# A change to a kernel

A Trainium2 kernel in Tile for eight cores. Each change is traced through the code before it is run; then its result is given, and at the end why.

## The inputs

From the reference program:

~~~python
kernel_name = 'mk_adj_preln_d1_adj_r2_3ef6f4'
~~~

The reference program's inputs, by name, type and shape, before any split over the cores:

~~~text
x: bfloat16 [2048, 512]
adj: bfloat16 [2048, 2048]
L0_gnn_W1: bfloat16 [512, 64]
L0_gnn_W2: bfloat16 [64, 64]
L0_gnn_W3: bfloat16 [512, 64]
L0_gnn_U1_0: bfloat16 [512, 512]
L0_gnn_U1_1: bfloat16 [512, 512]
L0_gnn_U2_0: bfloat16 [512, 512]
L0_gnn_U2_1: bfloat16 [512, 512]
L0_gnn_gamma: bfloat16 [512]
L0_gnn_beta: bfloat16 [512]
~~~

## The kernel

This version passes the check below.

~~~python
import math
from concourse import mybir
from concourse.masks import make_identity
F32 = mybir.dt.float32
BF16 = mybir.dt.bfloat16
ALU = mybir.AluOpType
ACTF = mybir.ActivationFunctionType
AX = mybir.AxisListType
N = 2048
D = 512
DA = 64
EPS = 1e-5
NIT = 10
ND = 1280
FLOOR = 0.0999 / N
GROUPS = [list(range(8))]
def input_shard_spec():
    rows = (("core_a", "core_b", "hbm"), None)
    return {"x": rows, "adj": rows}
def kernel(tc, ins, outs):
    nc = tc.nc
    x, adj, out = ins["x"], ins["adj"], outs[0]
    V, S, G, T = nc.vector, nc.scalar, nc.gpsimd, nc.tensor
    SYNC = mybir.DependencyInfo(mybir.DependencyClass.Sync, mybir.DependencyReason.DATA)
    with (
        tc.sbuf_pool(name="const", bufs=1) as cp,
        tc.sbuf_pool(name="work", bufs=2) as wp,
        tc.psum_pool(name="psL", bufs=3) as psL,
        tc.psum_pool(name="psT", bufs=2) as psT,
        tc.manual_schedule(engines={mybir.EngineType.PE}),
    ):
        def acc_tile(shape):
            return psL.tile(shape, F32, name="pl")
        S.preload_act_table_set("natural_log_exp_and_others")
        x_sb = cp.tile([128, 2, D], BF16, name="x_sb")
        for t in range(2):
            nc.sync.dma_start(out=x_sb[:, t, :], in_=x[t * 128 : (t + 1) * 128, :])
        W1 = cp.tile([128, 4, DA], BF16, name="W1")
        WKQ = cp.tile([128, 4, 2 * DA], BF16, name="WKQ")
        W2 = cp.tile([DA, DA], BF16, name="W2")
        nc.sync.dma_start(out=WKQ[:, :, :DA], in_=ins["L0_gnn_W3"][:, :].rearrange("(k p) m -> p k m", p=128))
        nc.sync.dma_start(out=W1[:], in_=ins["L0_gnn_W1"][:, :].rearrange("(k p) m -> p k m", p=128))
        nc.sync.dma_start(out=W2[:], in_=ins["L0_gnn_W2"][:, :])
        adj_sb = cp.tile([128, 2, N], BF16, name="adj_sb")
        for t in range(2):
            nc.sync.dma_start(out=adj_sb[:, t, :], in_=adj[t * 128 : (t + 1) * 128, :])
        gam = cp.tile([128, D], BF16, name="gam")
        bet = cp.tile([128, D], BF16, name="bet")
        ident = cp.tile([128, 128], BF16, name="ident")
        make_identity(nc, ident[:])
        eps_t = cp.tile([128, 1], F32, name="eps_t")
        G.memset(eps_t[:], EPS)
        warm_src = cp.tile([128, 512], BF16, name="warm_src")
        V.memset(warm_src[:], 0.0)
        cup = cp.tile([128, NIT + 1], F32, name="cup")
        cdn = cp.tile([128, NIT + 1], F32, name="cdn")
        for n in range(NIT):
            G.memset(cup[:, n : n + 1], -(0.5 ** (n + 1)))
            G.memset(cdn[:, n : n + 1], 0.5 ** (n + 1))
        G.memset(cup[:, NIT : NIT + 1], 0.0)
        G.memset(cdn[:, NIT : NIT + 1], 0.5 ** NIT)
        ones = cp.tile([128, 1], BF16, name="ones")
        G.memset(ones[:], 1.0)
        def warm(src, count, wid=512):
            pt = psT.tile([128, 512], F32, name="pt")
            for _ in range(count):
                T.matmul(pt[:, :wid], lhsT=src[:, :128], rhs=src[:, :wid], start=True, stop=True)
        def ln_stats(src, tag):
            st = wp.tile([128, 6], F32, name="st_" + tag)
            V.bn_stats(out=st[:], in_=src)
            mv = wp.tile([128, 2], F32, name="mv_" + tag)
            V.bn_aggr(out=mv[:], in_=st[:])
            rstd = wp.tile([128, 1], F32, name="rstd_" + tag)
            S.activation(out=rstd[:], in_=mv[:, 1:2], func=ACTF.Ln, bias=eps_t[:], scale=1.0)
            S.activation(out=rstd[:], in_=rstd[:], func=ACTF.Exp, scale=-0.5)
            return mv, rstd
        warm(warm_src, 9)
        w1t = cp.tile([DA, 4, 128], BF16, name="w1t")
        pw = psT.tile([DA, 4, 128], BF16, name="pt")
        for k in range(4):
            T.transpose(pw[:, k, :], W1[:, k, :], ident[:])
        V.tensor_copy(out=w1t[:], in_=pw[:])
        h = cp.tile([128, 2, D], BF16, name="h")
        for t in range(2):
            mv, rstd = ln_stats(x_sb[:, t, :], "a")
            hn = wp.tile([128, D], BF16, name="hn")
            V.tensor_scalar(out=hn[:], in0=x_sb[:, t, :], scalar1=mv[:, 0:1], scalar2=rstd[:], op0=ALU.subtract, op1=ALU.mult)
            V.tensor_scalar(out=h[:, t, :], in0=hn[:], scalar1=0.0, scalar2=None, op0=ALU.max)
        def transp(src2, name, engs):
            dst = cp.tile([128, 4, 256], BF16, name=name)
            for t in range(2):
                pt = psT.tile([128, 4, 128], BF16, name="pt")
                for k in range(4):
                    T.transpose(pt[:, k, :], src2[:, t, k * 128 : (k + 1) * 128], ident[:])
                copy(engs[t], dst[:, :, t * 128 : (t + 1) * 128], pt[:])
            return dst
        def copy(eng, dst, src):
            if eng == "v":
                V.tensor_copy(out=dst, in_=src)
            else:
                S.activation(out=dst, in_=src, func=ACTF.Copy)
        def gather(dst, src, pat):
            with tc.collective(replica_groups=GROUPS, shared_outs=[dst], sems=1) as cc:
                (recv,) = cc.sems
                inc = cc.remote_dma_broadcast_einops(dst, src, remote_sem=recv, repeat=pat)
                cc.wait_inc(recv, inc, acquire=[dst])
        def logits(KT, qt):
            res = []
            for t in range(2):
                halves = []
                for c in range(2):
                    pl = acc_tile([128, 1024])
                    for b in range(2):
                        T.matmul(pl[:, b * 512 : (b + 1) * 512], lhsT=qt[:, t * 128 : (t + 1) * 128],
                                 rhs=KT[:, 4 * c + 2 * b : 4 * c + 2 * b + 2, :], start=True, stop=True)
                    halves.append(pl)
                res.append(halves)
            return res
        def search_prep(lg, tag):
            P = cp.tile([128, 2, N], BF16, name="P" + tag)
            st = []
            for t in range(2):
                a, b = lg[t]
                mx = wp.tile([128, 2], F32, name="mx")
                V.reduce_max(out=mx[:, 0:1], in_=a[:], axis=AX.X)
                first = V.reduce_max(out=mx[:, 1:2], in_=b[:], axis=AX.X)
                if t == 0:
                    search_prep.first = first
                nm = wp.tile([128, 1], F32, name="nm")
                V.tensor_scalar(out=nm[:], in0=mx[:, 0:1], scalar1=mx[:, 1:2], scalar2=-1.0, op0=ALU.max, op1=ALU.mult)
                ss = wp.tile([128, 3], F32, name="ss")
                S.activation(out=P[:, t, :1024], in_=a[:], func=ACTF.Exp, bias=nm[:], scale=1.0, accum_out=ss[:, 0:1])
                S.activation(out=P[:, t, ND:], in_=b[:, ND - 1024 :], func=ACTF.Exp, bias=nm[:], scale=1.0, accum_out=ss[:, 1:2])
                S.activation(out=P[:, t, 1024:ND], in_=b[:, : ND - 1024], func=ACTF.Exp, bias=nm[:], scale=1.0, accum_out=ss[:, 2:3])
                stot = wp.tile([128, 1], F32, name="stot")
                V.reduce_sum(out=stot[:], in_=ss[:], axis=AX.X)
                w = wp.tile([128, 1], F32, name="w")
                S.activation(out=w[:], in_=stot[:], func=ACTF.Ln, scale=FLOOR)
                up = wp.tile([128, NIT + 1], F32, name="up")
                dn = wp.tile([128, NIT + 1], F32, name="dn")
                S.activation(out=dn[:], in_=cdn[:], func=ACTF.Exp, scale=w[:])
                S.activation(out=up[:], in_=cup[:], func=ACTF.Exp, scale=w[:])
                co = wp.tile([128, 3], F32, name="co")
                G.memset(co[:, 0:1], 2.0)
                G.memset(co[:, 1:2], -1.0)
                V.tensor_copy(out=co[:, 2:3], in_=dn[:, 0:1])
                lim = wp.tile([128, 1], F32, name="lim")
                V.tensor_scalar(out=lim[:], in0=stot[:], scalar1=0.2, scalar2=ss[:, 1:2], op0=ALU.mult, op1=ALU.subtract)
                df = wp.tile([128, NIT + 1], F32, name="df")
                V.tensor_tensor(out=df[:], in0=up[:], in1=dn[:], op=ALU.subtract)
                st.append((P[:, t, :], dn, df, co, lim))
            return st
        def search_iter(s, n):
            P, dn, df, co, lim = s
            th = co[:, 2:3]
            acc = wp.tile([128, 3], F32, name="acc")
            jv = wp.tile([128, ND], BF16, name="jv")
            ja = wp.tile([128, N - ND], BF16, name="ja")
            V.scalar_tensor_tensor(out=jv[:], in0=P[:, :ND], scalar=th, in1=P[:, :ND],
                                   op0=ALU.is_lt, op1=ALU.mult, accum_out=acc[:, 0:1])
            S.activation(out=ja[:], in_=P[:, ND:], func=ACTF.Abs, bias=th, scale=-1.0, accum_out=acc[:, 1:2])
            S.activation(out=ja[:], in_=P[:, ND:], func=ACTF.Sign, bias=th, scale=-1.0, accum_out=acc[:, 2:3])
            j3 = wp.tile([128, 3], F32, name="j3")
            w2 = wp.tile([128, 1], F32, name="w2")
            V.scalar_tensor_tensor(out=j3[:], in0=acc[:], scalar=1.0, in1=co[:], op0=ALU.mult, op1=ALU.mult, accum_out=w2[:])
            q = wp.tile([128, 1], F32, name="q")
            V.tensor_scalar(out=q[:], in0=w2[:], scalar1=lim[:], scalar2=df[:, n + 1 : n + 2], op0=ALU.is_le, op1=ALU.mult)
            V.scalar_tensor_tensor(out=th, in0=q[:], scalar=dn[:, n + 1 : n + 2], in1=th, op0=ALU.add, op1=ALU.mult)
            return ja
        def search(st):
            last = None
            for n in range(NIT):
                for t in range(2):
                    last = search_iter(st[t], n)
                    if n == NIT - 3 or n == NIT - 2 or (n == NIT - 1 and t == 0):
                        warm(last, 7)
        def mask(s, key):
            P, dn, df, co, lim = s
            rw = wp.tile([128, 5], F32, name="rw")
            A = wp.tile([128, N], BF16, name="A")
            for c in range(4):
                sl = slice(c * 512, (c + 1) * 512)
                V.scalar_tensor_tensor(out=A[:, sl], in0=P[:, sl], scalar=co[:, 2:3], in1=P[:, sl],
                                       op0=ALU.is_ge, op1=ALU.mult, accum_out=rw[:, c : c + 1])
            ri = cp.tile([128, 1], F32, name="ri" + key)
            V.reduce_sum(out=rw[:, 4:5], in_=rw[:, 0:4], axis=AX.X)
            V.reciprocal(out=ri[:], in_=rw[:, 4:5])
            return A, ri
        def to_cols(A, AT, t, engs):
            for b in range(4):
                pt = psT.tile([128, 4, 128], BF16, name="pt")
                for k in range(4):
                    j = b * 4 + k
                    T.transpose(pt[:, k, :], A[:, j * 128 : (j + 1) * 128], ident[:])
                copy(engs[b], AT[:, b * 4 : b * 4 + 4, t * 128 : (t + 1) * 128], pt[:])
        def rows_mm(po, AT, t, X, js, first=0, last=15):
            for j in js:
                T.matmul(po[:], lhsT=AT[:, j, t * 128 : (t + 1) * 128], rhs=X[:, j, :], start=(j == first), stop=(j == last))
        hT = transp(h, "hT", "vs")
        pw2 = acc_tile([128, 4, DA])
        def proj(lo, eng):
            dst = cp.tile([DA, 256], BF16, name="pj%d" % lo)
            pk = acc_tile([DA, 256])
            for k in range(4):
                T.matmul(pk[:], lhsT=WKQ[:, k, lo : lo + DA], rhs=hT[:, k, :], start=(k == 0), stop=(k == 3))
            copy(eng, dst[:], pk[:])
            return dst
        kt = proj(0, "v")
        KT0 = cp.tile([DA, 8, 256], BF16, name="KT0")
        gather(KT0[:], kt[:], "R p f -> S p R f")
        for k in range(4):
            T.matmul(pw2[:, k, :], lhsT=w1t[:, k, :], rhs=W2[:], start=True, stop=True)
        V.tensor_copy(out=WKQ[:, :, DA:], in_=pw2[:])
        qt = proj(DA, "v")
        warm(warm_src, 4)
        st0 = search_prep(logits(KT0, qt), "0")
        U = {}
        late = []
        for nm in ("U1_1", "U2_1", "U1_0", "U2_0"):
            U[nm] = cp.tile([128, 4, D], BF16, name=nm)
            late.append(nc.sync.dma_start(out=U[nm][:], in_=ins["L0_gnn_" + nm][:, :].rearrange("(k p) m -> p k m", p=128)))
        late.append(nc.sync.dma_start(out=gam[:], in_=ins["L0_gnn_gamma"][:].unsqueeze(0).to_broadcast([128, D])))
        late.append(nc.sync.dma_start(out=bet[:], in_=ins["L0_gnn_beta"][:].unsqueeze(0).to_broadcast([128, D])))
        for i in late:
            tc.add_manual_dep(i.ins, search_prep.first.ins.name, SYNC, reason="keep the queues free for the key exchange")
        kq = cp.tile([128, 2, 128], BF16, name="kq")
        for t in range(2):
            pk = acc_tile([128, 128])
            for k in range(4):
                T.matmul(pk[:], lhsT=hT[:, k, t * 128 : (t + 1) * 128], rhs=WKQ[:, k, :], start=(k == 0), stop=(k == 3))
            copy("s", kq[:, t, :], pk[:])
        hF = cp.tile([128, 16, D], BF16, name="hF")
        gather(hF[:], h[:], "R p t d -> S p (R t) d")
        kqF = cp.tile([128, 16, 128], BF16, name="kqF")
        gather(kqF[:], kq[:], "R p t d -> S p (R t) d")
        adjT = cp.tile([128, 16, 256], BF16, name="adjT")
        rs = cp.tile([128, 2], F32, name="rs")
        def adj_prep():
            for t in range(2):
                for b in range(4):
                    pt = psT.tile([128, 4, 128], BF16, name="pt")
                    for k in range(4):
                        j = b * 4 + k
                        T.transpose(pt[:, k, :], adj_sb[:, t, j * 128 : (j + 1) * 128], ident[:])
                    copy("s", adjT[:, b * 4 : b * 4 + 4, t * 128 : (t + 1) * 128], pt[:])
            for t in range(2):
                pr = acc_tile([128, 1])
                for j in range(16):
                    T.matmul(pr[:], lhsT=adjT[:, j, t * 128 : (t + 1) * 128], rhs=ones[:], start=(j == 0), stop=(j == 15))
                V.tensor_scalar(out=rs[:, t : t + 1], in0=pr[:], scalar1=1.0, scalar2=1e-12, op0=ALU.add, op1=ALU.max)
            V.reciprocal(out=rs[:], in_=rs[:])
        def adj_mm(Xown, Xfull, t):
            po = acc_tile([128, D])
            T.matmul(po[:], lhsT=ident[:], rhs=Xown[:, t, :], start=True, stop=False)
            rows_mm(po, adjT, t, Xfull, range(16), first=-1)
            return po
        def r_hop():
            adj_prep()
            Xf1 = cp.tile([128, 2, D], BF16, name="Xf1")
            for t in range(2):
                po = adj_mm(h, hF, t)
                S.activation(out=Xf1[:, t, :], in_=po[:], func=ACTF.Copy, scale=rs[:, t : t + 1])
            Xf1T = transp(Xf1, "Xf1T", "vv")
            wv = cp.tile([128, 2, D], BF16, name="wv")
            for t in range(2):
                po = acc_tile([128, D])
                for k in range(4):
                    T.matmul(po[:], lhsT=Xf1T[:, k, t * 128 : (t + 1) * 128], rhs=U["U1_1"][:, k, :], start=(k == 0), stop=(k == 3))
                copy("s", wv[:, t, :], po[:])
            wF = cp.tile([128, 16, D], BF16, name="wF")
            gather(wF[:], wv[:], "R p t d -> S p (R t) d")
            return Xf1T, wv, wF
        p0 = tc.tile_snap_priority()
        Xf1T, wv, wF = r_hop()
        span = tc.tile_snap_priority() - p0
        with tc.high_priority(offset=span):
            search(st0)
        AT0 = cp.tile([128, 16, 256], BF16, name="AT0")
        kt1 = cp.tile([DA, 256], BF16, name="kt1")
        qt1 = cp.tile([DA, 256], BF16, name="qt1")
        Am, ri0 = zip(*[mask(st0[t], "0%d" % t) for t in range(2)])
        def kq_rows(t):
            pk = acc_tile([128, 128])
            rows_mm(pk, AT0, t, kqF, range(16))
            kq1 = wp.tile([128, 128], BF16, name="kq1")
            V.tensor_scalar(out=kq1[:], in0=pk[:], scalar1=ri0[t][:], scalar2=None, op0=ALU.mult)
            return kq1
        def kq_cols(kq1, t):
            pt = psT.tile([DA, 2, 128], BF16, name="pt")
            T.transpose(pt[:, 0, :], kq1[:, :DA], ident[:])
            T.transpose(pt[:, 1, :], kq1[:, DA:], ident[:])
            copy("v", kt1[:, t * 128 : (t + 1) * 128], pt[:, 0, :])
            copy("s", qt1[:, t * 128 : (t + 1) * 128], pt[:, 1, :])
        to_cols(Am[0], AT0, 0, "ssss")
        a = kq_rows(0)
        to_cols(Am[1], AT0, 1, "svsv")
        kq_cols(a, 0)
        a = kq_rows(1)
        kq_cols(a, 1)
        KT1 = cp.tile([DA, 8, 256], BF16, name="KT1")
        gather(KT1[:], kt1[:], "R p f -> S p R f")
        warm(warm_src, 7)
        st1 = search_prep(logits(KT1, qt1), "1")
        base = cp.tile([128, 2, D], F32, name="base")
        xb = cp.tile([128, 2, D], F32, name="xb")
        vv = cp.tile([128, 2, D], BF16, name="vv")
        vF = cp.tile([128, 16, D], BF16, name="vF")
        def a_hop():
            Xa1 = cp.tile([128, 2, D], BF16, name="Xa1")
            for t in range(2):
                po = acc_tile([128, D])
                rows_mm(po, AT0, t, hF, range(16))
                S.activation(out=Xa1[:, t, :], in_=po[:], func=ACTF.Copy, scale=ri0[t][:])
            Xa1T = transp(Xa1, "Xa1T", "vv")
            for t in range(2):
                po = acc_tile([128, D])
                for k in range(4):
                    T.matmul(po[:], lhsT=Xa1T[:, k, t * 128 : (t + 1) * 128], rhs=U["U2_1"][:, k, :], start=(k == 0), stop=(k == 3))
                copy("s", vv[:, t, :], po[:])
            gather(vF[:], vv[:], "R p t d -> S p (R t) d")
            for t in range(2):
                G.tensor_tensor(out=xb[:, t, :], in0=x_sb[:, t, :], in1=bet[:], op=ALU.add)
                po = acc_tile([128, D])
                T.matmul(po[:], lhsT=ident[:], rhs=h[:, t, :], start=True, stop=False)
                for k in range(4):
                    T.matmul(po[:], lhsT=Xf1T[:, k, t * 128 : (t + 1) * 128], rhs=U["U1_0"][:, k, :], start=False, stop=False)
                for k in range(4):
                    T.matmul(po[:], lhsT=Xa1T[:, k, t * 128 : (t + 1) * 128], rhs=U["U2_0"][:, k, :], start=False, stop=(k == 3))
                copy("s", base[:, t, :], po[:])
                po = adj_mm(wv, wF, t)
                V.scalar_tensor_tensor(out=base[:, t, :], in0=po[:], scalar=rs[:, t : t + 1], in1=base[:, t, :], op0=ALU.mult, op1=ALU.add)
        p0 = tc.tile_snap_priority()
        a_hop()
        span = tc.tile_snap_priority() - p0
        with tc.high_priority(offset=span):
            search(st1)
        AT1 = cp.tile([128, 16, 256], BF16, name="AT1")
        Am, ri1 = zip(*[mask(st1[t], "1%d" % t) for t in range(2)])
        po0, po1 = acc_tile([128, D]), acc_tile([128, D])
        to_cols(Am[0], AT1, 0, "ssss")
        rows_mm(po0, AT1, 0, vF, range(12))
        to_cols(Am[1], AT1, 1, "svsv")
        rows_mm(po0, AT1, 0, vF, range(12, 16))
        rows_mm(po1, AT1, 1, vF, range(16))
        for t, po in enumerate((po0, po1)):
            y = wp.tile([128, D], F32, name="y")
            V.scalar_tensor_tensor(out=y[:], in0=po[:], scalar=ri1[t][:], in1=base[:, t, :], op0=ALU.mult, op1=ALU.add)
            mv, rstd = ln_stats(y[:], "b")
            V.scalar_tensor_tensor(out=y[:], in0=y[:], scalar=mv[:, 0:1], in1=gam[:], op0=ALU.subtract, op1=ALU.mult)
            o_sb = cp.tile([128, D], BF16, name="o%d" % t)
            V.scalar_tensor_tensor(out=o_sb[:], in0=y[:], scalar=rstd[:], in1=xb[:, t, :], op0=ALU.mult, op1=ALU.add)
            oF = cp.tile([128, 8, D], BF16, name="oF%d" % t)
            gather(oF[:], o_sb[:], "R p d -> S p R d")
            nc.sync.dma_start(out=out[:, :].rearrange("(r t p) d -> p t r d", t=2, p=128)[:, t], in_=oF[:])
~~~

## The check

Each version is built for the chip and then run in the instruction-level simulator with its race detector on. The run must end, and the outputs must be finite and agree with the reference within bounds. A version can fail by a data race, a semaphore race, a deadlock, NaN or inf, wrong values, a read of memory that it has not written, or a refusal by the build. The simulator fills memory that was never written with NaN and refuses most reads of bytes that still belong to an earlier tile. Tile gives a tile its slot at its first write; tiles of one tag take their slots in the order in which the code first writes them, while other ready work may be reordered; a deadlock over slots is found when the kernel is built.

## Change 1, to the kernel above

~~~diff
--- before.py
+++ after.py
@@ -11,7 +11,7 @@
 DA = 64
 EPS = 1e-5
 NIT = 10
-ND = 1280
+ND = 1344
 FLOOR = 0.0999 / N
 GROUPS = [list(range(8))]
 def input_shard_spec():
@@ -164,8 +164,8 @@
             w2 = wp.tile([128, 1], F32, name="w2")
             V.scalar_tensor_tensor(out=j3[:], in0=acc[:], scalar=1.0, in1=co[:], op0=ALU.mult, op1=ALU.mult, accum_out=w2[:])
             q = wp.tile([128, 1], F32, name="q")
-            V.tensor_scalar(out=q[:], in0=w2[:], scalar1=lim[:], scalar2=df[:, n + 1 : n + 2], op0=ALU.is_le, op1=ALU.mult)
-            V.scalar_tensor_tensor(out=th, in0=q[:], scalar=dn[:, n + 1 : n + 2], in1=th, op0=ALU.add, op1=ALU.mult)
+            G.tensor_scalar(out=q[:], in0=w2[:], scalar1=lim[:], scalar2=df[:, n + 1 : n + 2], op0=ALU.is_le, op1=ALU.mult)
+            G.scalar_tensor_tensor(out=th, in0=q[:], scalar=dn[:, n + 1 : n + 2], in1=th, op0=ALU.add, op1=ALU.mult)
             return ja
         def search(st):
             last = None
~~~

### Trace

1. The hunks in order.
 - Hunk 1: `ND = 1280` becomes 1344. It touches the column split of `P` in `search_prep`, the tiles `jv` (`[128, ND]`) and `ja` (`[128, N - ND]`), and two of the three Exp slices.
 - Hunk 2: in `search_iter`, the `tensor_scalar` writing `q` and the `scalar_tensor_tensor` writing `th = co[:, 2:3]` move from `V` to `G`. They touch `q`, `w2`, `lim`, `df`, `dn`, `co`, all SBUF `wp` tiles. No tag, shape or pool changes.

2. Slices with ND = 1344. `P[:, t, :1024]` takes `a`, 1024 wide. `P[:, t, ND:]` is 2048 - 1344 = 704 wide, and `b[:, ND - 1024 :]` is `b[:, 320:]`, 1024 - 320 = 704. `P[:, t, 1024:ND]` is 320, and `b[:, : 320]` is 320. The three cover 0..2047 once each. In the search, `jv` is 1344 against `P[:, :1344]`, and `ja` is 704 against `P[:, 1344:]`. All shapes agree.

3. Does the threshold formula hide the old 1280? With w = N - ND, the Abs pass gives the sum of |th - p| and the Sign pass gives (#below - #above). Write B for the sum of p below th in the tail, and Q for the tail total `ss[:, 1:2]`. Sum |th - p| = th·(#below - #above) - B + (Q - B). The dot product with `co` = (2, -1, th) gives 2·acc0 - (th·s + Q - 2B) + th·s = 2·(acc0 + B) - Q. The limit is `lim = 0.2*stot - ss[:, 1:2]`, so the test is (total below) <= 0.1·stot. No width enters, and `ss[:, 1:2]` is still accumulated over `P[:, t, ND:]`. The split is free; only rounding moves.

4. Space. `jv` grows by 64 bf16 = 128 bytes and `ja` shrinks by 128 bytes; each has 2 bufs, so the sum is unchanged.

5. Operand legality on GpSimd. `q`, `w2`, `lim`, `df`, `dn` and `co` all come from `wp`, an SBUF pool, so the ban on GpSimd access to PSUM is not met. `lim[:]`, `df[:, n+1:n+2]` and `dn[:, n+1:n+2]` are `[128, 1]` fp32 scalars. Index n + 1 reaches 10 at n = 9, inside NIT + 1 = 11 columns. Neither moved instruction has an accumulator output.

6. Does GpSimd have these two instructions? The kernel uses `G.memset` and `G.tensor_tensor`. `tensor_scalar` is an elementwise form with two scalars. `scalar_tensor_tensor` on GpSimd is seen nowhere else in this kernel, and the Trainium skill lists tensor_copy, memset, tensor_tensor and iota on GpSimd without saying that a fused form is excluded. No printed line decides this; it remains a risk of a build refusal.

7. Arithmetic. `is_le` gives 1 or 0, times df gives up - dn or 0; then (q + dn)·th is up·th or dn·th. The same fp32 operation order applies, so values are unchanged if the engine performs these ops on fp32.

8. Ordering. Is `th` safe when GpSimd writes it in place? Readers in trip n: the `V.scalar_tensor_tensor` on `jv`, two ACT passes with `bias=th`, and the `j3` multiply reading `co[:]`. The writer in G comes after `q`, which depends on `w2`, which depends on `acc` from both engines. The ACT passes finish before `j3`. The next trip's V and S reads are RAW on G. Tile tracks these dependencies and emits the semaphores; only PE is in `manual_schedule`. The two G instructions are neighbours through `q`: the skill warns that consecutive Pool instructions do not form a barrier between cores when one reads partitions another core wrote. Here each partition reads its own `q[p]`, the same core's slice. That warning does not apply, and Tile also tracks q.

9. Slots. Each of `q`, `w2`, `acc`, `j3` has 2 bufs and is first written in order t0, t1, t0, t1. At trip (n, t) a `q` slot is reused from (n - 1, t), whose last reader is the G `th` write. That write precedes trip (n, t)'s `th` reads, hence its `q`. No cycle. `co`, `dn`, `df`, `lim` hold two slots, one per t; `search_prep` for "1" comes after the `mask(st0[t])` reads.

10. GpSimd queue order. Could a G instruction block ahead of the search? Other G work includes `co` memsets and `xb` adds in `a_hop`, which depend on `x_sb` and `bet`, long loaded. The gathers' issuing queue is not printed; if they share Pool, a trigger waits on its source, such as `wv` or `vv`, none of which needs `st` of the same search. So no cycle appears from these. The shared SBUF port with V delays, but does not deadlock.

11. First reads after the move: `co[:, 2:3]` is first written by `V.tensor_copy` from `dn`, before G reads it; `co[:, 0:2]` by G memsets. `mask` reads `co[:, 2:3]` on V after the final G write, a tracked RAW.

12. Weighing. Split, formula, slots and ordering close. The riskiest new access is the in-place `th` write on G read by V and S, closed by the dependence through `w2` and tracked tile accesses. The one open matter is step 6: refusal of `G.scalar_tensor_tensor`. The forecast is a pass, with a build refusal as the leading alternative.

Verdict before the run: it passes the check (chance of passing: 69 in 100).

### Result

The version was refused by the build.

~~~text
ValueError: I-504: Engine Pool is invalid for TensorScalarPtr instruction. Must be DVE. A scalar_tensor_tensor runs only on the Vector engine (DVE), and the compiler refuses the program. Use nc.vector.scalar_tensor_tensor
~~~

## Trying a fix

Step 6 names this refusal as its open risk. I-504, Pool invalid for TensorScalarPtr, is the moved `G.scalar_tensor_tensor` writing `th`, the only one on `G`. Since `dn` and `th` are `[128, 1]`, a two-scalar `G.tensor_scalar` computes the same `(q + dn) * th` and keeps the move.

~~~diff
--- before.py
+++ after.py
@@ -166,5 +166,5 @@
             q = wp.tile([128, 1], F32, name="q")
             G.tensor_scalar(out=q[:], in0=w2[:], scalar1=lim[:], scalar2=df[:, n + 1 : n + 2], op0=ALU.is_le, op1=ALU.mult)
-            G.scalar_tensor_tensor(out=th, in0=q[:], scalar=dn[:, n + 1 : n + 2], in1=th, op0=ALU.add, op1=ALU.mult)
+            G.tensor_scalar(out=th, in0=q[:], scalar1=dn[:, n + 1 : n + 2], scalar2=th, op0=ALU.add, op1=ALU.mult)
             return ja
         def search(st):
~~~

No `scalar_tensor_tensor` is left on `G`, and the values and their order are unchanged. Tile still tracks `q` and `th`, and each partition uses only its own values. No tile or byte is added. The remaining risk is that Pool also refuses `tensor_scalar` with two pointer scalars, though the message names only the other form, or that an output equal to its scalar operand is refused. A pass is likelier. Chance of passing: 84 in 100.

The patched version passed the check.

The run confirms that the refusal is gone and that the outputs agree with the reference in the simulator; the patched version was not run on a chip. The patch cures the fault: the refused instruction is replaced by one that GpSimd takes, with the same arithmetic, and no order is added. It gives up no part of the change. Putting only the `th` line back on `V` is another place to mend, untried.

## Why change 1 failed

The message states the rule that decides the case: a `scalar_tensor_tensor` runs only on the Vector engine, whatever its operands. A `tensor_scalar` with two `[128, 1]` scalars is not under it, as the passing run shows. In the kernel before the change, the `V` prefix on the `th` update was what protected it.

On a chip. The build refuses this version, so no program exists and nothing reaches a chip.

The trace in hindsight. Step 6 named the right instruction, saw that its legality on GpSimd was open, and left it as "a risk of a build refusal"; step 12 forecast a pass all the same. The printed code gave a hint: every other `scalar_tensor_tensor` is on `V`, while `G` only does `memset` and `tensor_tensor` in the kernel's own lines. The step's list of GpSimd instructions shows at most what is known to run there; a form missing from it is not thereby allowed, and the rule itself comes from the message.

Step 5 holds for what it checks, memory space and columns; whether the engine takes the instruction is the separate question of step 6. The slice widths of step 2 and the byte counts of step 4 recount correctly, and the algebra of step 3 holds. The patched version keeps `ND = 1344` and the `G.tensor_scalar` that writes `q`, so neither stood in the way of a pass.

To carry over. When a change moves an instruction from `V` to `G`, check that GpSimd accepts that instruction at all, apart from its operands: `scalar_tensor_tensor` is refused there, while a `tensor_scalar` with two `[128, 1]` scalars built and passed here.
